# A change to a kernel

A Trainium2 kernel in Tile for eight cores. Each change is traced through the code before it is run; then its result is given, and at the end why.

## The inputs

From the reference program:

~~~python
kernel_name = 'mk_sandwich_d1_jaxref_r4_68d77b'
~~~

The reference program's inputs, by name, type and shape, before any split over the cores:

~~~text
L0_attn_x: bfloat16 [2, 4096, 256]
L0_attn_W_in: bfloat16 [256, 1024]
L0_attn_conv_w: bfloat16 [512, 1, 4]
L0_attn_conv_b: bfloat16 [512]
L0_attn_W_xproj: bfloat16 [512, 48]
L0_attn_W_dt: bfloat16 [16, 512]
L0_attn_b_dt: bfloat16 [512]
L0_attn_A_log: bfloat16 [512, 16]
L0_attn_D_skip: bfloat16 [512]
L0_attn_W_out: bfloat16 [512, 256]
L0_ffn_router: bfloat16 [256, 8]
L0_ffn_experts_gate: bfloat16 [8, 256, 128]
L0_ffn_experts_up: bfloat16 [8, 256, 128]
L0_ffn_experts_down: bfloat16 [8, 128, 256]
L0_ffn_shared_gate: bfloat16 [256, 256]
L0_ffn_shared_up: bfloat16 [256, 256]
L0_ffn_shared_down: bfloat16 [256, 256]
~~~

## The kernel

This version passes the check below. Parts that the changes do not touch are left out, as marked.

~~~python
import numpy as np
import concourse.bass as bass
import concourse.tile as tile
# ... lines 4 to 9 stand in the diff
ALU = mybir.AluOpType
AF = mybir.ActivationFunctionType
NCH = 4
# ... lines 13 to 20 stand in the diff
ENG = mybir.EngineType
def input_shard_spec():
    q = ("core_b", "hbm")
    return {
        "L0_attn_W_dt": (None, q),
# ... lines 26 to 29 left out
class Vt:
    def __init__(self, mk, tag=None, bufs=0):
        self.mk, self.tag, self.bufs = mk, tag, bufs
        self.t = mk() if tag is None and mk is not None else None
        self.alloc = tag is None
# ... lines 35 to 40 stand in the diff
    def __init__(self):
        self.ops = []
# ... lines 43 to 51 stand in the diff
        for v in o.vts:
            v.ops.append(o)
        for v in w:
            v.writers.append(o)
        deps.discard(o)
# ... lines 57 to 63 stand in the diff
        for o in left:
            o.nd = len(o.deps)
# ... lines 66 to 71 stand in the diff
            t = 0.0
            for v in o.vts:
                if not v.alloc:
                    q = tags.setdefault(v.tag, [])
                    if len(q) >= v.bufs:
                        for u in q[len(q) - v.bufs].ops:
                            if u.fin is None:
# ... lines 79 to 111 stand in the diff
                nleft -= 1
                for v in o.vts:
                    v.alloc = True
                continue
            for v in o.vts:
# ... lines 117 to 120 left out
            if e == "T":
                if o.keepwarm:
                    have = sum(k for tt, k in pe if tt > st - 3.41)
                    nd = max(0, min(3, -int(-(COLS - have - o.cols) // 512)))
# ... lines 125 to 148 left out
def kernel(tc, ins, outs):
    nc = tc.nc
    V, G, S, T, Y = nc.vector, nc.gpsimd, nc.scalar, nc.tensor, nc.sync
# ... lines 152 to 156 left out
    xd = [nc.dram_tensor(f"xd{c}", [96, 2, 8, 64], BF) for c in range(NCH)]
    db = nc.dram_tensor("db", [128, 8, 1024], BF)
    od = [nc.dram_tensor(f"od{c}", [8, 128, 512], BF) for c in range(NCH)]
    with ExitStack() as es:
# ... lines 161 to 172 left out
        uz_r = [uz2[c % 2] for c in range(NCH)]
        dg_r = [dg2[c % 2] for c in range(NCH)]
        yg_r = [const.tile([128, 8, TT], BF, name=f"ygr{c}") for c in range(NCH)]
        xt = [const.tile([128, 2, 256], BF, name=f"xt{c}") for c in range(NCH)]
# ... lines 177 to 179 left out
        ENGS = {"V": V, "G": G, "S": S}
        O = Sched()
        NS = 16 * NCH
        BB = (0, 1)
# ... lines 184 to 186 left out
        def W(shape, dt, name, bufs=2, pool=work, tag=None):
            tag = tag or name
            return Vt(lambda: pool.tile(shape, dt, name=name, tag=tag, bufs=bufs), (pool.name if hasattr(pool, "name") else id(pool), tag), bufs)
        def PG(shape, dt, name):
            return Vt(lambda: psg.tile(shape, dt, name=name, tag="g"), "psg", 2)
        def PD(shape, dt, name):
            return Vt(lambda: psd.tile(shape, dt, name=name, tag="dbu"), "psd", 2)
        def D(q, cost, dma, fn, r=(), w=(), key=0.0, after=()):
            return O(q, cost, fn, r, w, key, after, dma=dma)
        class Mark:
            def __init__(self):
                self.writers, self.ops, self.alloc = [], [], True
        XT = [Mark() for _ in range(NCH)]
# ... lines 200 to 213 left out
        D("G", .5, 1.5, lambda: G.dma_start(out=cw[:], in_=ins["L0_attn_conv_w"].rearrange("c o k -> (o c k)").partition_broadcast(128)), w=[cw], key=-101)
        def ctile(shape, dt, name):
            return C(lambda: const.tile(shape, dt, name=name))
        ident = ctile([128, 128], BF, "ident")
        zt = ctile([128, 1024], BF, "zt")
# ... lines 219 to 224 stand in the diff
        Ddiag = ctile([128, 128], BF, "Ddiag")
        al16 = ctile([128, 16], BF, "al16")
        cb16, cb32 = ctile([128, 4], BF, "cb16"), ctile([128, 4], F32, "cb32")
        bd16, bd32 = ctile([128, 1], BF, "bd16"), ctile([128, 1], F32, "bd32")
# ... lines 229 to 231 left out
        Wout = ctile([128, 4, 256], BF, "Wout")
        Wr = ctile([128, 2, 8], BF, "Wr")
        Wgu = ctile([128, 2, 2, 1280], BF, "Wgu")
        Wd = ctile([128, 10, 256], BF, "Wd")
        DBZ = Mark()
        def mkid():
            make_identity(nc, ident[:])
        O("G", 1.2, mkid, w=[ident], key=-100)
# ... lines 240 to 245 stand in the diff
        Gq = [
            D("G", .55, .1, lambda: G.dma_start(out=cb16[:], in_=ins["L0_attn_conv_b"].rearrange("(j p) -> p j", p=128)), w=[cb16], key=-100),
            D("G", .55, .1, lambda: G.dma_start(out=al16[:], in_=ins["L0_attn_A_log"][:, :]), w=[al16], key=-99),
            D("G", .55, .8, lambda: G.dma_start(out=Wz[:], in_=ins["L0_attn_W_in"][:, 512:1024].rearrange("(k p) c -> p k c", p=128)), w=[Wz], key=-69),
# ... lines 250 to 261 left out
            w4o = O({"V": .62, "G": 1.15}, 0, lambda e, i=i: ENGS[e].tensor_tensor(W4[:, i // 2, i % 2, :], W_in_sb[:, i % 2, 0:512], cw[:, :, i // 2], ALU.mult),
              r=[W_in_sb, cw], w=[W4], key=-70 + i)
# ... lines 264 to 267 left out
        D("G", .55, .1, lambda: G.dma_start(out=ds16[:], in_=ins["L0_attn_D_skip"].rearrange("(p o) -> p o", o=1)), w=[ds16], key=-50, after=[wm, w4o])
        O("V", .1, lambda: V.tensor_copy(cb32[:], cb16[:]), r=[cb16], w=[cb32], key=-68)
        for k0, s0 in ((0, 32), (32, 0), (64, 0)):
            O("V", .1, lambda k0=k0, s0=s0: V.tensor_copy(Wx96[:, :, k0:k0 + 16], Wx[:, :, s0:s0 + 16]), r=[Wx, Wx96], w=[Wx96], key=-60)
# ... lines 272 to 286 stand in the diff
            blk[w].append(o)
            return o
        class LN:
            def __init__(self, name, key, w, p=128):
                self.st = W([128, 2, 6], F32, name + "st", tag="lnst", bufs=6)
                self.mv = W([128, 2, 2], F32, name + "mv", tag="lnmv", bufs=6)
                self.rs = W([128, 2, 1], F32, name + "rs", tag="lnrs", bufs=6)
                self.nb = W([128, 2, 1], F32, name + "nb", tag="lnnb", bufs=6)
                self.key, self.w, self.p = key, w, p
            def stats(self, i, src, dep):
                p = self.p
                def f():
                    V.bn_stats(self.st[:p, i, :], src())
                    V.bn_aggr(self.mv[:p, i, :], self.st[:p, i, :])
                O("V", .44, f, r=dep, w=[self.st, self.mv], key=self.key)
            def rstd(self, i0=0, i1=2, nb=True):
                p = self.p
# ... lines 304 to 309 stand in the diff
                        G.tensor_tensor(self.rs[:p, i0:i1], self.rs[:p, i0:i1], mhalf[:p, i0:i1], ALU.pow)
                    return O("G", 1.0, pw, r=[self.mv, mhalf], w=[self.rs], key=self.key + .1)
# ... lines 312 to 321 stand in the diff
                    e = e or next(iter(engs))
                    if e == "V":
                        V.tensor_scalar(dst(), src(), self.mv[:p, i, 0:1], self.rs[:p, i, 0:1], ALU.subtract, ALU.mult)
                    elif e == "S":
                        S.activation(dst(), src(), AF.Identity, scale=self.rs[:p, i, 0:1], bias=self.nb[:p, i, 0:1])
                    else:
                        G.tensor_scalar(dst(), src(), self.rs[:p, i, 0:1], self.nb[:p, i, 0:1], ALU.mult, ALU.add)
                rr = list(r) + [self.mv, self.rs]
                if "S" in engs or "G" in engs:
                    rr.append(self.nb)
                return O(engs, 0, f, r=rr, w=w, key=self.key + .3 if key is None else key)
        haloT = ctile([128, 2, 48], BF, "haloT")
        cc = es.enter_context(tc.collective(
            replica_groups=[list(range(8))],
            shared_outs=[t[:] for t in uz2] + [t[:] for t in dg2] + [t[:] for t in yg_r] + [t[:] for t in xd] + [t[:] for t in od],
            sems=5 * NCH + 2))
        def send(i, dst, src, **kw):
            return i, dst, cc.remote_dma_broadcast_einops(dst, src, remote_sem=cc.sems[i], **kw)
        def recv(tok, **kw):
            i, dst, inc = tok
            cc.wait_inc(cc.sems[i], inc, acquire=[dst], **kw)
        ST = [dict() for _ in range(NCH)]
        def F_ln(c, k, w):
            st = ST[c]
            l = LN("l1", k, w)
            xn = W([128, 2, 256], BF, "xn")
            for b in BB:
# ... lines 349 to 355 stand in the diff
                    for b in BB:
                        T.transpose(tp[:, kk, b, :], xn[:, b, kk * 128:(kk + 1) * 128], ident[:])
            O("T", .35, trp, r=[xn, ident], w=[tp], key=k + .4)
            xnT = st["xnT"] = W([128, 2, 2, 2, 67], BF, "xnT")
            O({"S": .62, "V": .62} if c < 2 else {"S": .62, }, 0, lambda e="S": (S.copy if e == "S" else V.tensor_copy)(xnT[:].rearrange("p k b g t -> p (k b g) t")[:, :, 3:67],
                                                            tp[:].rearrange("p k b (g t) -> p (k b g) t", g=2)), r=[tp], w=[xnT], key=k + .5)
            O("V", .15, lambda: V.tensor_copy(xnT[:].rearrange("p k b g t -> p (k b) g t")[:, :, :, 0:3],
                                              haloT[:].rearrange("p k (b c g i) -> p (k b) c g i", b=2, c=NCH, g=2)[:, :, c]), r=[haloT], w=[xnT], key=k + .6)
        def F_proj(c, k, w, on):
# ... lines 365 to 367 left out
            xnT = st["xnT"]
            usv = lambda: us[:].rearrange("p (b j) w t -> p j w b t", b=2)
            for i in range(4):
                ww, jj = divmod(i, 2)
                kk = k + i * .3 + (.6 if i >= 2 else 0)
                ps = PG([128, 2, 2, 128], F32, "fps") if not (c == 0 and i < 2) else PD([128, 2, 2, 2, 128], F32, "fpd")
                pv = (lambda ps=ps: ps[:]) if not (c == 0 and i < 2) else (lambda ps=ps: ps[:, 0])
# ... lines 375 to 403 left out
        def F_x(c, k):
# ... lines 405 to 423 left out
            bs = W([128, 2, 4, 16], BF, "bs")
            O("S", .4, lambda: S.copy(xo[0:64], xp[0:64]), r=[xp], w=[xo], key=k + .1)
            O("V", .34, lambda: V.tensor_tensor(xo[64:96], xp[64:96], xo[32:64], ALU.subtract), r=[xp, xo], w=[xo], key=k + .3)
            O("V", .36, lambda: V.tensor_copy(xs[:], xo[:].unsqueeze(2).to_broadcast([96, 2, 4, 128])), r=[xo], w=[xs], key=k + .35)
            O("S", .3, lambda: S.copy(bs[:], pb[:].unsqueeze(2).to_broadcast([128, 2, 4, 16])), r=[pb], w=[bs], key=k + .2)
            DB = st["DB"] = Mark()
            prev = ST[c - 1]["sd"] if c else None
# ... lines 431 to 437 left out
        def F_send(c, k, gate, dgate=()):
            st = ST[c]
            XD, UZ, DG = st["XD"], st["UZ"], st["DG"] = Mark(), Mark(), [Mark(), Mark()]
# ... lines 441 to 444 left out
            dts = st["dts"] = W([48, CH], BF, "dts", bufs=1)
# ... lines 446 to 448 left out
            da = list(gate)
            if c == 0:
                dchk = W([48, 1], BF, "dchk", bufs=1)
                da.append(O("G", .1, lambda: G.tensor_copy(dchk[:], dts[:, 0:1]), r=[dts], w=[dchk], key=k + .2))
            for nh in range(2):
                hs = slice(nh * 512, nh * 512 + 512)
                if c == 0:
                    da.append(st["sd"]) if nh else None
                    st["sd"] = D("G", .1, 2.95, lambda hs=hs, nh=nh: recv(send(21 if nh else 4, dg_r[c][:, :, hs], db[:, :, hs], rearrange="R p S f -> S p R f")),
                                 r=[st["DBH"][nh]], w=[DG[nh]], key=k + .3, after=list(da))
# ... lines 459 to 465 stand in the diff
            dl = st["delta"] = W([128, CH], F32, "delta")
            v = W([128, 8, 128], BF, "v", bufs=1)
            for hf in range(2):
                sl = slice(hf * 512, hf * 512 + 512)
                dp = PG([128, 512], F32, "dp")
                O("T", .27, lambda dp=dp, sl=sl: T.matmul(dp[:], Wdt[:], st["dts"][:, sl], start=True, stop=True), r=[st["dts"], Wdt], w=[dp], key=k, after=[on])
                B(.62, lambda dp=dp, sl=sl: S.activation(dl[:, sl], dp[:], AF.Softplus, bias=bd32[:, 0:1]), w, on, r=[dp, bd32], wr=[dl], key=k + .1)
                O({"V": .62} if c == 0 else {"G": 1.1}, 0,
                  lambda e="V" if c == 0 else "G", sl=sl, hf=hf: ENGS[e].tensor_tensor(v[:, :, hf * 64:hf * 64 + 64], dl[:, sl].rearrange("p (r t) -> p r t", r=8),
                                                              uz_r[c][:, :, hf * 64:hf * 64 + 64], ALU.mult), r=[dl, st["UZ"]], w=[v], key=k + 1)
            vp = PG([128, 8, 128], BF, "vp")
            def tr():
                for r in range(8):
                    T.transpose(vp[:, r, :], v[:, r, :], ident[:])
            O("T", .53, tr, r=[v], w=[vp], key=k + 1.5)
# ... lines 481 to 494 stand in the diff
                if n % 2 == 0:
# ... lines 496 to 506 stand in the diff
                        T.matmul(dp[:, 0, :], ident[:], zt[:, 0:512], start=True, stop=True)
                    dgv = dg_r[c][:].rearrange("p r (h t n) -> p r h n t", h=2, n=8)
                    for r in range(8):
                        for g in range(2):
                            T.matmul(dp[:, g, r * 64:r * 64 + 64], vT[g * 64:g * 64 + 64, r, :],
                                     dgv[g * 64:g * 64 + 64, r, n // 8, n % 8, :], start=True, stop=True)
                fo = O("T", .28, fill, r=[vT, st["DG"][n // 8]], w=[dp], key=s - 2)
                fo.crit, fo.keepwarm, fo.cols = True, True, 512
# ... lines 515 to 575 stand in the diff
                    for q in range(2):
                        T.matmul(lg[:, b, :], xT[:, q, b, :], Wr[:, q, :], start=(q == 0), stop=(q == 1))
            O("T", .25, ml, r=[xT, Wr], w=[lg], key=k + 2.2)
            m8, nm = W([128, 2, 8], F32, "m8"), W([128, 2], F32, "nm")
            lgs, ex, sm = W([128, 2, 8], F32, "lgs"), W([128, 2, 8], F32, "ex"), W([128, 2], F32, "sm")
            rc, co = W([128, 2], F32, "rc"), W([128, 2, 8], F32, "co")
            st["co"] = co
            def rt():
# ... lines 584 to 595 stand in the diff
                    V.scalar_tensor_tensor(co[:, b, :], lgs[:, b, :], m8[:, b, 1:2], ex[:, b, :], ALU.is_ge, ALU.mult)
                for b in BB:
                    V.tensor_scalar(co[:, b, :], co[:, b, :], rc[:, b:b + 1], None, ALU.mult)
            O("V", .45, rco, r=[ex, sm, lgs, m8], w=[co, rc], key=k + 2.6)
        def P_gate(c, k, w, on):
            st = ST[c]
            xT = st["xT"]
            tail = c == NCH - 1
            for b in BB:
                st["sg", b] = W([128, 1280], BF, "sg")
# ... lines 606 to 612 stand in the diff
                    sg = st["sg", b]
                    gv = (lambda gp=gp, b=b, fn=fn: gp[:, b, 0:fn]) if tail else (lambda gp=gp, fn=fn: gp[:, 0:fn])
                    kk = k + .2 * (b * 3 + fi)
                    def mg(gv=gv, b=b, f0=f0, fn=fn):
# ... lines 617 to 620 left out
        def P_up(c, k, kb=1.0):
            st = ST[c]
            tail = c == NCH - 1
            xT, co = st["xT"], st["co"]
            for b in BB:
                sg = st["sg", b]
                ups = []
# ... lines 628 to 634 stand in the diff
                            T.matmul(up[:, 0:fn], xT[:, q, b, :], Wgu[:, 1, q, f0:f0 + fn], start=(q == 0), stop=(q == 1))
                    O("T", .53 * fn / 512, mu, r=[xT, Wgu, co, sg], w=[up], key=kk + .2 * fi)
                uc = W([128, 512], BF, "ffu", bufs=2)
                H = st["H", b] = [Mark(), Mark(), Mark()]
# ... lines 639 to 647 left out
                O("V", .35, lambda sg=sg, uc=uc: V.tensor_tensor(sg[:, 512:1024], sg[:, 512:1024], uc[:], ALU.mult), r=[sg, uc], w=[H[1]], key=kk + .6)
                O("V", .35, lambda sg=sg, up=ups[2]: V.tensor_tensor(sg[:, 1024:1280], sg[:, 1024:1280], up[:, 0:256], ALU.mult), r=[sg, ups[2]], w=[H[2]], key=kk + .5)
        def P_dn(c, k, kb=1.0):
            st = ST[c]
            tail = c == NCH - 1
            ff = st["ff"] = W([128, 2, 256], F32, "ff", bufs=1)
            for b in BB:
# ... lines 655 to 699 stand in the diff
                                                                 in_=od[c][:, g * 64:g * 64 + 64, b * 256:(b + 1) * 256]), r=[OD], key=k + 3)
        for i in range(WARM):
            wt = PD([128, 2, 512], F32, "wt")
            def warm(wt=wt):
# ... lines 704 to 710 stand in the diff
        lh.stats(0, lambda: xh[:, :], [XH])
        lh.rstd(0, 1, nb=False)
        O("V", .1, lambda: V.tensor_tensor(lh.rs[:48, 0], lh.rs[:48, 0], hmask[:, 0:1], ALU.mult), r=[lh.rs, HM], w=[lh.rs], key=-78.8)
        xnh = ctile([48, 256], BF, "xnh")
# ... lines 715 to 720 left out
        O("V", .2, lambda: V.tensor_copy(haloT[:], hps[:]), r=[hps], w=[haloT], key=-78.4)
# ... lines 722 to 724 left out
        O("V", .1, lambda: V.tensor_scalar(Aneg[:], Aneg[:], -1.0, None, ALU.mult), r=[Aneg], w=[Aneg], key=-10)
# ... lines 726 to 732 left out
        expon[0] = tab(EXPSET, -4, list(blk[PB]))
        F_x(1, -30)
        load_late([ST[0]["sd"]])
        load_x(2, 1.2)
# ... lines 737 to 778 stand in the diff
~~~

## The check

Each version is built for the chip and then run in the instruction-level simulator with its race detector on. The run must end, and the outputs must be finite and agree with the reference within bounds. A version can fail by a data race, a semaphore race, a deadlock, NaN or inf, wrong values, a read of memory that it has not written, or a refusal by the build. The simulator fills memory that was never written with NaN and refuses most reads of bytes that still belong to an earlier tile. Tile gives a tile its slot at its first write; tiles of one tag take their slots in the order in which the code first writes them, while other ready work may be reordered; a deadlock over slots is found when the kernel is built.

## Change 1, to the kernel above

~~~diff
--- before.py
+++ after.py
@@ -4,6 +4,7 @@
 from concourse import mybir
 from concourse.masks import make_identity
 from concourse.expressions import smax
+from collections import defaultdict
 from contextlib import ExitStack
 BF = mybir.dt.bfloat16
 F32 = mybir.dt.float32
@@ -13,8 +14,10 @@
 CH = 1024
 TT = 128
 EPS = 1e-5
+EO = (0, 1, 2, 3, 8, 9, 4, 5, 6, 7)
 DAB = 8
 TOL = 0.3
+DELTA = 0.15
 COLS = 3500
 WARM = 26
 LAT = 0.12
@@ -35,6 +38,11 @@
         self.ops, self.writers = [], []
     def __getitem__(self, k):
         return self.t[k]
+class Half:
+    def __init__(self, v, b):
+        self.v, self.b = v, b
+    def __getitem__(self, k):
+        return self.v.t[:, self.b][k]
 class Op:
     pass
 class Sched:
@@ -43,9 +51,13 @@
     def __call__(self, eng, cost, fn, r=(), w=(), key=0.0, after=(), dma=0.0, lat=0.0):
         o = Op()
         o.alts = eng if isinstance(eng, dict) else {eng: cost}
+        o.pen, o.prev = {}, None
+        o.tset, o.settab, o.lock = None, None, 0
         o.crit, o.keepwarm, o.warm, o.cols = False, False, False, None
         o.fn, o.key, o.dma, o.lat, o.fin, o.users = fn, key, dma, lat, None, []
-        o.vts = list(dict.fromkeys(list(r) + list(w)))
+        r = [v.v if isinstance(v, Half) else v for v in r]
+        w = [v.v if isinstance(v, Half) else v for v in w]
+        o.vts = list(dict.fromkeys(r + w))
         deps = set(a for a in after if a is not None)
         for v in r:
             deps.update(v.writers)
@@ -57,7 +69,7 @@
         o.deps = deps
         self.ops.append(o)
         return o
-    def run(self, weight=0.3):
+    def run(self):
         free, tags = {}, {}
         dmafree = 0.0
         left = list(self.ops)
@@ -66,6 +78,9 @@
         for o in left:
             for d in o.deps:
                 d.users.append(o)
+            if o.prev is not None:
+                o.nd += 1
+                o.prev.users.append(o)
         ready = [o for o in left if o.nd == 0]
         nleft = len(left)
         def slot(o):
@@ -79,33 +94,42 @@
                                 return None
                             t = max(t, u.fin + LAT)
             return t
-        pe, started = [], False
+        pe, started, cur, lock = [], False, None, 0
         while nleft:
             best, cand, crit = {}, [], {}
             for o in ready:
+                if o.tset is not None and o.tset != cur or o.settab and lock:
+                    continue
                 t = slot(o)
                 if t is None:
                     continue
                 for d in o.deps:
                     t = max(t, d.fin + LAT)
-                emin = min(max(t, free.get(e, 0.0)) + c for e, c in o.alts.items())
+                emin = min(max(t, free.get(e, 0.0)) + c + o.pen.get(e, 0.0) for e, c in o.alts.items())
                 for e, c in o.alts.items():
                     st = max(t, free.get(e, 0.0))
-                    if st + c > emin + 0.6:
+                    if st + c + o.pen.get(e, 0.0) > emin + 0.6:
                         continue
                     cand.append((e, st, o, c))
                     if o.crit:
                         crit[e] = min(crit.get(e, 1e9), st)
+            cand = [q for q in cand if q[2].crit or q[1] + q[3] <= crit.get(q[0], 1e9) + TOL]
+            emn = {}
+            for e, st, o, c in cand:
+                emn[e] = min(emn.get(e, 1e9), st)
             for e, st, o, c in cand:
                 if not o.crit and st + c > crit.get(e, 1e9) + TOL:
                     continue
-                sc = (st + weight * o.key, o.key)
-                if e not in best or sc < best[e][0]:
+                sc = (o.key, st)
+                if st <= emn[e] + DELTA and (e not in best or sc < best[e][0]):
                     best[e] = (sc, st, o, c)
             assert best, [(o.fn, o.key) for o in ready]
             e, (sc, st, o, c) = min(best.items(), key=lambda kv: kv[1][1])
             if o.keepwarm:
                 started = True
+            if o.settab:
+                cur = o.settab
+            lock += o.lock
             if o.warm and started:
                 ready.remove(o)
                 o.fin, o.st = st, st
@@ -219,6 +243,7 @@
         Wdt = ctile([48, 128], BF, "Wdt")
         mhalf = ctile([128, 2, 1], F32, "mhalf")
         epst = ctile([128, 1], F32, "epst")
+        efull = ctile([128, 2, 8], F32, "efull")
         Wx96 = ctile([128, 4, 96], BF, "Wx96")
         W4 = ctile([128, 4, 2, 512], BF, "W4")
         Aneg = ctile([128, 16], F32, "Aneg")
@@ -240,6 +265,7 @@
         O("V", .3, lambda: V.memset(zt[:], 0.0), w=[zt], key=-100)
         O("V", .1, lambda: V.memset(epst[:], EPS), w=[epst], key=-100)
         O("V", .1, lambda: V.memset(mhalf[:], -0.5), w=[mhalf], key=-99)
+        O("V", .1, lambda: V.memset(efull[:], float(np.e)), w=[efull], key=-1)
         wm = O("V", .1, lambda: V.memset(Wdt[:], 0.0), w=[Wdt], key=-99)
         O("V", .1, lambda: V.memset(Wx96[:], 0.0), w=[Wx96], key=-99)
         D("Y", .4, 6.0, lambda: Y.dma_start(out=db[:], in_=zt[:].unsqueeze(1).to_broadcast([128, 8, 1024])), r=[zt], w=[DBZ], key=-90)
@@ -272,15 +298,19 @@
         O("V", .1, lambda: V.tensor_copy(bd32[:], bd16[:]), r=[bd16], w=[bd32], key=-30)
         O("V", .1, lambda: V.tensor_copy(ds32[:], ds16[:]), r=[ds16], w=[ds32], key=-29)
         O("V", .1, lambda: V.tensor_scalar(Ddiag[:], ident[:], ds32[:, 0:1], None, ALU.mult), r=[ds32, ident], w=[Ddiag], key=-28)
-        win = [[] for _ in range(NCH + 3)]
-        blk = [[] for _ in range(NCH + 3)]
+        win, blk = defaultdict(list), defaultdict(list)
         expon, blkon = {}, {}
         EXPSET, SILUSET, SPSET = "natural_log_exp_and_others", "silu_and_others", "softplus"
         def tab(name, key, after):
-            return O("S", 1.28, lambda: S.preload_act_table_set(name), key=key, after=after)
+            o = O("S", 1.28, lambda: S.preload_act_table_set(name), key=key, after=after)
+            o.settab = name
+            return o
         def A(cost, fn, w, **kw):
-            o = O("S", cost, fn, after=list(kw.pop("after", ())) + [expon.get(w)], w=kw.pop("wr", ()), **kw)
-            win[w].append(o)
+            hold = w is not None and w != "any"
+            o = O("S", cost, fn, after=list(kw.pop("after", ())) + ([expon.get(w)] if hold else []), w=kw.pop("wr", ()), **kw)
+            o.tset = EXPSET
+            if hold:
+                win[w].append(o)
             return o
         def B(cost, fn, w, on, **kw):
             o = O("S", cost, fn, after=list(kw.pop("after", ())) + [on], w=kw.pop("wr", ()), **kw)
@@ -304,6 +334,10 @@
                 def f():
                     S.activation(self.rs[:p, i0:i1], self.mv[:p, i0:i1, 1:2], AF.Ln, bias=epst[:p, 0:1])
                     S.activation(self.rs[:p, i0:i1], self.rs[:p, i0:i1], AF.Exp, scale=-0.5)
+                if self.w == "G":
+                    def pv():
+                        G.tensor_scalar(self.rs[:p, i0:i1], self.mv[:p, i0:i1, 1:2], EPS, -0.5, ALU.add, ALU.pow)
+                    return O("G", .8, pv, r=[self.mv], w=[self.rs], key=self.key + .1)
                 if self.w is None:
                     def pw():
                         G.tensor_scalar(self.rs[:p, i0:i1], self.mv[:p, i0:i1, 1:2], EPS, None, ALU.add)
@@ -312,10 +346,14 @@
                 o = A(.5, f, self.w, r=[self.mv, epst], wr=[self.rs], key=self.key + .1)
                 if nb:
                     def g():
-                        for i in range(i0, i1):
-                            G.tensor_scalar(self.nb[:, i], self.mv[:, i, 0:1], self.rs[:, i, 0:1], -1.0, ALU.mult, ALU.mult)
-                    O("G", .3, g, r=[self.mv, self.rs], w=[self.nb], key=self.key + .2)
+                        V.scalar_tensor_tensor(self.nb[:, i0:i1], self.mv[:, i0:i1, 0:1], -1.0, self.rs[:, i0:i1], ALU.mult, ALU.mult)
+                    O("V", .08, g, r=[self.mv, self.rs], w=[self.nb], key=self.key + .2)
                 return o
+            def cent(self, i, dst, src, r, w):
+                return O("V", .34, lambda: V.tensor_scalar(dst(), src(), self.mv[:self.p, i, 0:1], None, ALU.subtract), r=list(r) + [self.mv], w=w, key=self.key + .2)
+            def scale_add(self, i, dst, src, add, r, w, after=()):
+                return O("V", .34, lambda: V.scalar_tensor_tensor(dst(), src(), self.rs[:self.p, i, 0:1], add(), ALU.mult, ALU.add), r=list(r) + [self.rs], w=w,
+                         key=self.key + .3, after=after)
             def apply(self, engs, i, dst, src, r, w, key=None):
                 p = self.p
                 def f(e=None):
@@ -349,7 +387,7 @@
                 l.stats(b, lambda b=b: xt[c][:, b, :], [XT[c]])
             l.rstd(nb=c >= 2)
             for b in BB:
-                l.apply({"V": .3} if c < 2 else {"G": .53, "S": .5}, b, lambda b=b: xn[:, b, :], lambda b=b: xt[c][:, b, :], [XT[c]], [xn])
+                l.apply({"V": .3} if c < 2 else {"S": .5}, b, lambda b=b: xn[:, b, :], lambda b=b: xt[c][:, b, :], [XT[c]], [xn])
             tp = PG([128, 2, 2, 128], BF, "tp")
             def trp():
                 for kk in range(2):
@@ -459,7 +497,7 @@
                     st["sd"].lat = .6
             if c:
                 st["sd"] = D("G", .1, 5.9, lambda: recv(send(5 * c + 4, dg_r[c][:], db[:], rearrange="R p S f -> S p R f")),
-                             r=[st["DB"]], w=DG, key=k + .3, after=da)
+                             r=[st["DB"], dts], w=DG, key=k + 1, after=da)
                 st["sd"].lat = .6
         def D_sp(c, k, w, on):
             st = ST[c]
@@ -481,14 +519,23 @@
             vT = st["vT"] = W([128, 8, 128], BF, "vT")
             O({"S": 1.05, "V": 1.1} if c == 0 else {"S": 1.05}, 0, lambda e="S": (S.copy if e == "S" else V.tensor_copy)(vT[:], vp[:]), r=[vp], w=[vT], key=k + 1.7)
         EXPO, CT, DA, DP, HP, HC, YA, HL = {}, {}, {}, {}, {}, {}, {}, {}
+        HM_, CL, EX = {}, [None], [None]
+        def E_chunk(c, n0, n1, w):
+            dl = ST[c]["delta"]
+            for n in range(n0, n1):
+                dA = DA[16 * c + n] = W([128, CH], F32, "dA", bufs=DAB)
+                A(1.06, lambda dA=dA, n=n: S.activation(dA[:], dl[:], AF.Exp, scale=Aneg[:, n:n + 1]), w, r=[dl, Aneg], wr=[dA], key=16 * c + n - 12)
+                O.ops[-1].prev, EX[0] = EX[0], O.ops[-1]
         def S_chunk(c):
             st = ST[c]
-            dl, vT, w = st["delta"], st["vT"], c
+            vT = st["vT"]
             yp = st["yp"] = Vt(lambda: psy.tile([128, 2, 512], F32, name="yp"), "yp", 1)
             hl = HL[c] = W([128, 16], BF, "hls")
+            hm = HM_[c] = [Mark() for _ in range(8)]
             def dskip():
                 for hf in BB:
                     T.matmul(yp[:, hf, :], Ddiag[:], uz_r[c][:, :, hf * 64:hf * 64 + 64], start=True, stop=False)
+            YA = []
             ya = O("T", .53, dskip, r=[st["UZ"], Ddiag], w=[yp], key=16 * c + 1)
             for n in range(16):
                 s = 16 * c + n
@@ -496,11 +543,11 @@
                     ct = CT[s // 2] = W([128, 2, CH], BF, "Cbc", bufs=3, pool=big)
                     if s == 0:
                         O("G", .1, lambda ct=ct: G.memset(ct[:, 0, 0:2], 0.0), w=[ct], key=-20, after=[ST[0]["sd"]])
-                    D("Y", .4, 1.6, lambda ct=ct, n=n: Y.dma_start(out=ct[:], in_=xd[c][n:n + 2].rearrange("n g r t -> n (g r t)").partition_broadcast(128)),
+                    cl = D("Y", .4, 1.6, lambda ct=ct, n=n: Y.dma_start(out=ct[:], in_=xd[c][n:n + 2].rearrange("n g r t -> n (g r t)").partition_broadcast(128)),
                       r=[st["XD"], ct], w=[ct], key=s - 3.5, after=[ST[0]["sd"]] if c == 0 else [])
+                    cl.prev, CL[0] = CL[0], cl
                     h = HP[s // 2] = W([128, 2, CH], BF, "h", bufs=3, pool=big)
-                dA = W([128, CH], F32, "dA", bufs=DAB)
-                A(1.06, lambda dA=dA, n=n: S.activation(dA[:], dl[:], AF.Exp, scale=Aneg[:, n:n + 1]), w, r=[dl, Aneg], wr=[dA], key=s - 3)
+                dA = DA[s]
                 dp = PD([128, 2, 512], F32, "dbu")
                 def fill(nd=0, dp=dp, n=n):
                     for m in range(nd):
@@ -515,61 +562,117 @@
                 hlp = HL.get(c - 1)
                 O("V", 2.24, lambda h=h, dA=dA, dp=dp, n=n: V.tensor_tensor_scan(
                     h[:, n % 2, :], dA[:], dp[:].rearrange("p g f -> p (g f)"), 0.0 if c == 0 else hlp[:, n:n + 1], ALU.mult, ALU.add),
-                  r=[dA, dp] + ([hlp] if hlp else []), w=[h], key=s)
+                  r=[dA, dp] + ([HM_[c - 1][n // 2]] if hlp else []), w=[h], key=s)
+                if hlp:
+                    O.ops[-1].vts.append(hlp)
+                    hlp.ops.append(O.ops[-1])
                 hc = W([128, CH], BF, "hc", bufs=3)
-                O({"V": .62} if s == NS - 1 else {"G": 2.1, "V": .62} if s == NS - 2 else {"G": 2.1}, 0,
-                  lambda e="V" if s == NS - 1 else "G", hc=hc, h=h, ct=ct, n=n: ENGS[e].tensor_tensor(hc[:], h[:, n % 2, :], ct[:, n % 2, :], ALU.mult),
-                  r=[h, ct], w=[hc], key=s + .1)
+                if s == NS - 1:
+                    for g in BB:
+                        ho = O("V", .34, lambda g=g, hc=hc, h=h, ct=ct, n=n: V.tensor_tensor(hc[:, g * 512:(g + 1) * 512], h[:, n % 2, g * 512:(g + 1) * 512],
+                                                                                      ct[:, n % 2, g * 512:(g + 1) * 512], ALU.mult), r=[h, ct], key=-100)
+                        ho.vts.append(hc)
+                        ya = O("T", .27, lambda g=g, hc=hc: T.matmul(yp[:, g, :], ident[:], hc[:, g * 512:(g + 1) * 512], start=False, stop=True), r=[], key=-100, after=[ya, ho])
+                        ya.vts += [hc, yp]
+                        YA.append(ya)
+                    break
+                O({"G": 2.1, "V": .62}, 0, lambda e, hc=hc, h=h, ct=ct, n=n: ENGS[e].tensor_tensor(hc[:], h[:, n % 2, :], ct[:, n % 2, :], ALU.mult),
+                  r=[h, ct], w=[hc], key=s + .1 if s < NS - 2 else -100).pen = {"V": 0.0 if s >= NS - 2 else 5.0}
                 if n % 2 and c < NCH - 1:
-                    O({"G": .15, "S": .25}, 0, lambda e, h=h, n=n: (S.copy if e == "S" else G.tensor_copy)(hl[:, n - 1:n + 1], h[:, :, CH - 1]), r=[h], w=[hl], key=s + .5)
+                    O("S", .12, lambda h=h, n=n: S.copy(hl[:, n - 1:n + 1], h[:, :, CH - 1]), r=[h], w=[hm[n // 2]], key=s - 30)
+                    O.ops[-1].vts.append(hl)
+                    hl.ops.append(O.ops[-1])
                 def yacc(hc=hc, n=n):
                     for hf in BB:
                         T.matmul(yp[:, hf, :], ident[:], hc[:, hf * 512:(hf + 1) * 512], start=False, stop=(n == 15))
-                ya = O("T", .53, yacc, r=[hc], w=[yp], key=s + 1, after=[ya])
+                ya = O("T", .53, yacc, r=[hc], w=[yp], key=s + 1 if s < NS - 3 else -100, after=[ya])
             yg = W([128, 8, 128], BF, "yg", bufs=1)
-            k = 16 * c + 17
+            k = 16 * c + 9 if c < NCH - 1 else -100
             for g in BB:
                 O("V", .62, lambda g=g: V.tensor_tensor(yg[:, :, g * 64:g * 64 + 64], yp[:, g].rearrange("p (r t) -> p r t", r=8),
-                                                   uz_r[c][:, :, 128 + g * 64:192 + g * 64], ALU.mult), r=[yp, st["UZ"]], w=[yg], key=k)
+                                                   uz_r[c][:, :, 128 + g * 64:192 + g * 64], ALU.mult), r=[st["UZ"]] + ([] if YA else [yp]), w=[yg], key=k, after=YA[g:g + 1])
+                if YA:
+                    O.ops[-1].vts.append(yp)
             YS, YR = Mark(), Mark()
             st["YR"] = YR
             def sy():
                 st["ytok"] = send(5 * c + 2, yg_r[c][:], yg[:], rearrange="R p S t -> S p R t")
-            D("G", .1, .75, sy, r=[yg], w=[YS], key=k + .1).lat = 1.5
+            st["sy"] = D("G", .1, .75, sy, r=[yg], w=[YS], key=k + .1)
+            st["sy"].lat = 1.5
             st["yw"] = O("G", .1, lambda: recv(st["ytok"], block_collective=c < NCH - 1), r=[YS], w=[YR], key=k + .2)
         def P_a(c, k, w):
             st = ST[c]
             tail = c == NCH - 1
-            op = PG([128, 2, 256], F32, "op")
+            op = (PD if tail else PG)([128, 2, 256], F32, "op")
             def mo(b):
                 for q in range(4):
                     T.matmul(op[:, b, :], yg_r[c][:, b * 4 + q, :], Wout[:, q, :], start=(q == 0), stop=(q == 3))
+            if tail:
+                x1 = st["x1"] = W([128, 2, 256], F32, "x1")
+                xn2 = W([128, 2, 256], BF, "xn2", bufs=1)
+                xc = W([128, 2, 256], F32, "xc", bufs=1)
+                MO, X1, XN = ([Mark(), Mark()] for _ in range(3))
+                st["XN"] = XN
+                l2 = [LN("l2", k + b, w) for b in BB]
+                l3 = [LN("l3", k + b + 2, w) for b in BB]
+                for b in BB:
+                    O("T", .53, lambda b=b: mo(b), r=[st["YR"], Wout], w=[MO[b]], key=k).vts.append(op)
+                    op.ops.append(O.ops[-1])
+                for b in BB:
+                    l2[b].stats(b, lambda b=b: op[:, b, :], [MO[b]])
+                    op.ops.append(O.ops[-1])
+                    l2[b].rstd(b, b + 1, nb=False)
+                    oc = l2[b].cent(b, lambda b=b: xc[:, b, :], lambda b=b: op[:, b, :], [MO[b]], [])
+                    oc.vts.append(xc)
+                    op.ops.append(oc)
+                    oa = l2[b].scale_add(b, lambda b=b: x1[:, b, :], lambda b=b: xc[:, b, :], lambda b=b: xt[c][:, b, :], [XT[c]], [X1[b]], after=[oc])
+                    oa.vts += [xc, x1]
+                    x1.writers.append(oa)
+                    l3[b].stats(b, lambda b=b: x1[:, b, :], [X1[b]])
+                    st["l3r", b] = l3[b].rstd(b, b + 1, nb=False)
+                    l3[b].apply({"V": .34}, b, lambda b=b: xn2[:, b, :], lambda b=b: x1[:, b, :], [X1[b]], [XN[b]]).vts.append(xn2)
+                st["xn2"] = xn2
+                return
             for b in BB:
                 O("T", .53, lambda b=b: mo(b), r=[st["YR"], Wout], w=[op], key=k)
+                O.ops[-1].tset, O.ops[-1].lock = EXPSET, 1
             l2 = LN("l2", k + .5, w)
             for b in BB:
                 l2.stats(b, lambda b=b: op[:, b, :], [op])
-            l2.rstd(nb=not tail)
+            st["l2r"] = l2.rstd(nb=True)
+            st["l2r"].lock = -2
             x1 = st["x1"] = W([128, 2, 256], F32, "x1")
             for b in BB:
-                l2.apply({"V": .34} if tail else {"S": .5}, b, lambda b=b: x1[:, b, :], lambda b=b: op[:, b, :], [op], [x1])
-            for b in BB:
-                O({"V": .34} if tail else {"G": .65}, 0, lambda e="V" if tail else "G", b=b: ENGS[e].tensor_tensor(x1[:, b, :], x1[:, b, :], xt[c][:, b, :], ALU.add), r=[x1, XT[c]], w=[x1], key=k + 1)
+                l2.apply({"S": .5}, b, lambda b=b: x1[:, b, :], lambda b=b: op[:, b, :], [op], [x1])
+            for b in BB:
+                O("G", .65, lambda b=b: G.tensor_tensor(x1[:, b, :], x1[:, b, :], xt[c][:, b, :], ALU.add), r=[x1, XT[c]], w=[x1], key=k + 1)
             l3 = LN("l3", k + 1.5, w)
             xn2 = W([128, 2, 256], BF, "xn2", bufs=1)
             for b in BB:
                 l3.stats(b, lambda b=b: x1[:, b, :], [x1])
-            l3.rstd(nb=not tail)
-            for b in BB:
-                l3.apply({"V": .34} if tail else {"S": .5, "G": .53}, b, lambda b=b: xn2[:, b, :], lambda b=b: x1[:, b, :], [x1], [xn2])
+            l3.rstd(nb=True)
+            for b in BB:
+                l3.apply({"S": .5}, b, lambda b=b: xn2[:, b, :], lambda b=b: x1[:, b, :], [x1], [xn2])
+            st["xn2"] = xn2
+        def P_b(c, k, w):
+            st = ST[c]
+            xn2 = st["xn2"]
+            tail = c == NCH - 1
+            xT = st["xT"] = W([128, 2, 2, 128], BF, "xT", bufs=1)
             tp = PG([128, 2, 2, 128], BF, "tp2")
-            def tr():
-                for q in range(2):
-                    for b in BB:
-                        T.transpose(tp[:, q, b, :], xn2[:, b, q * 128:(q + 1) * 128], ident[:])
-            O("T", .35, tr, r=[xn2], w=[tp], key=k + 2)
-            xT = st["xT"] = W([128, 2, 2, 128], BF, "xT", bufs=1)
-            O("S", .62, lambda: S.copy(xT[:], tp[:]), r=[tp], w=[xT], key=k + 2.1)
+            for bs in ((0,), (1,)) if tail else (BB,):
+                def tr(bs=bs):
+                    for q in range(2):
+                        for b in bs:
+                            T.transpose(tp[:, q, b, :], xn2[:, b, q * 128:(q + 1) * 128], ident[:])
+                tro = O("T", .17 * len(bs), tr, r=[st["XN"][bs[0]]] if tail else [xn2], w=[tp], key=k + 2)
+                if tail:
+                    tro.vts.append(xn2)
+                    tpo = O("S" if bs[0] == 0 else "V", .41, lambda e=S.copy if bs[0] == 0 else V.tensor_copy, b=bs[0]: e(xT[:, :, b, :], tp[:, :, b, :]), w=[xT], key=k + 2.1, after=[tro])
+                    tpo.vts.append(tp)
+                    tp.ops.append(tpo)
+                else:
+                    O("S", .62, lambda: S.copy(xT[:], tp[:]), r=[tp], w=[xT], key=k + 2.1)
             lg = PG([128, 2, 8], F32, "lg")
             def ml():
                 for b in BB:
@@ -584,12 +687,23 @@
                 V.tensor_copy(lgs[:], lg[:])
                 for b in BB:
                     V.max(m8[:, b, :], lgs[:, b, :])
-                V.tensor_scalar(nm[:].unsqueeze(2), m8[:, :, 0:1], -1.0, None, ALU.mult)
-            O("V", .4, rt, r=[lg], w=[lgs, m8, nm], key=k + 2.3)
+                if tail:
+                    for b in BB:
+                        V.tensor_scalar(sh[:, b, :], lgs[:, b, :], m8[:, b, 0:1], None, ALU.subtract)
+                else:
+                    V.tensor_scalar(nm[:].unsqueeze(2), m8[:, :, 0:1], -1.0, None, ALU.mult)
+            if tail:
+                sh = W([128, 2, 8], F32, "sh", bufs=1)
+                O("V", .5, rt, r=[lg], w=[lgs, m8, sh], key=k + 2.3)
+                O("G", .7, lambda: G.tensor_tensor(ex[:], efull[:], sh[:], ALU.pow), r=[efull, sh], w=[ex], key=k + 2.4)
+                O("V", .1, lambda: V.tensor_reduce(sm[:], ex[:], mybir.AxisListType.X, ALU.add), r=[ex], w=[sm], key=k + 2.5)
+            else:
+                O("V", .4, rt, r=[lg], w=[lgs, m8, nm], key=k + 2.3)
             def rx():
                 for b in BB:
                     S.activation(ex[:, b, :], lgs[:, b, :], AF.Exp, bias=nm[:, b:b + 1], accum_out=sm[:, b:b + 1])
-            A(.6, rx, w, r=[lgs, nm], wr=[ex, sm], key=k + 2.4)
+            if not tail:
+                st["rx"] = A(.6, rx, w, r=[lgs, nm], wr=[ex, sm], key=k + 2.4)
             def rco():
                 V.reciprocal(rc[:], sm[:])
                 for b in BB:
@@ -606,7 +720,7 @@
             for fi in range(3):
                 f0, fn = FG[fi]
                 if tail:
-                    gp = PD([128, 2, 512], F32, "gpt")
+                    gp = PD([128, 2, 512], F32, "gpt") if fi < 2 else PG([128, 2, 256], F32, "gpu")
                 for b in BB:
                     if not tail:
                         gp = PG([128, 512], F32, "gp")
@@ -628,7 +742,16 @@
                 kk = k + b * kb
                 for fi in range(3):
                     f0, fn = FG[fi]
-                    up = PG([128, 512], F32, "up")
+                    if not tail:
+                        up = PG([128, 512], F32, "up")
+                    elif fi < 2:
+                        if b == 0:
+                            st["ut", fi] = PD([128, 2, 512], F32, "upt")
+                        up = Half(st["ut", fi], b)
+                    else:
+                        if b == 0:
+                            st["ut", fi] = PG([128, 2, 256], F32, "upu")
+                        up = Half(st["ut", fi], b)
                     ups.append(up)
                     def mu(up=up, b=b, f0=f0, fn=fn):
                         for q in range(2):
@@ -655,45 +778,67 @@
                 sg, H = st["sg", b], st["H", b]
                 kk = k + b * kb
                 hT = W([128, 10, 128], BF, "hT", bufs=2)
-                for e0 in (0, 5):
-                    hp = PG([128, 5, 128], BF, "hp")
-                    def th(hp=hp, sg=sg, e0=e0):
-                        for e in range(5):
-                            T.transpose(hp[:, e, :], sg[:, (e0 + e) * 128:(e0 + e + 1) * 128], ident[:])
-                    O("T", .33, th, r=[sg] + (H[:2] if e0 == 0 else H[1:]), w=[hp], key=kk + .1 * (e0 == 5))
-                    O({"S": .73, "V": .74} if tail else {"S": .73}, 0, lambda e="S", hT=hT, hp=hp, e0=e0: (S.copy if e == "S" else V.tensor_copy)(hT[:, e0:e0 + 5, :], hp[:]), r=[hp], w=[hT], key=kk + .2)
+                hpt = PD([128, 10, 128], BF, "hpt") if tail else None
+                for e0, e1 in ((0, 6), (6, 10)):
+                    hp = hpt if tail else PG([128, 6, 128], BF, "hp")
+                    o0 = 0 if tail else e0
+                    def th(hp=hp, sg=sg, e0=e0, e1=e1, o0=o0):
+                        for e in range(e0, e1):
+                            T.transpose(hp[:, e - o0, :], sg[:, EO[e] * 128:(EO[e] + 1) * 128], ident[:])
+                    tho = O("T", .067 * (e1 - e0), th, r=[sg] + ([H[0], H[2]] if e0 == 0 else [H[1]]), w=[hp], key=kk + .1 * (e0 != 0))
+                    cp = O({"S": .2 + .106 * (e1 - e0), "V": .2 + .106 * (e1 - e0)} if tail else {"S": .2 + .106 * (e1 - e0)}, 0,
+                           lambda e="S", hT=hT, hp=hp, e0=e0, e1=e1, o0=o0: (S.copy if e == "S" else V.tensor_copy)(hT[:, e0:e1, :], hp[:, e0 - o0:e1 - o0, :]),
+                           r=[] if tail else [hp], w=[hT], key=kk + .2, after=[tho])
+                    if tail:
+                        cp.vts.append(hp)
+                        hp.ops.append(cp)
                 fo = PG([128, 256], F32, "fo")
                 pm = []
                 for e0 in (0, 5):
                     def dn(fo=fo, hT=hT, e0=e0):
                         for e in range(e0, e0 + 5):
-                            T.matmul(fo[:], hT[:, e, :], Wd[:, e, :], start=(e == 0), stop=(e == 9))
+                            T.matmul(fo[:], hT[:, e, :], Wd[:, EO[e], :], start=(e == 0), stop=(e == 9))
                     pm = [O("T", .67, dn, r=[hT, Wd], w=[fo], key=kk + .4, after=pm)]
-                O("S", .4, lambda fo=fo, b=b: S.copy(ff[:, b, :], fo[:]), r=[fo], w=[ff], key=kk + .6)
+                st["fo", b] = fo
+                if not tail:
+                    O("S", .4, lambda fo=fo, b=b: S.copy(ff[:, b, :], fo[:]), r=[fo], w=[ff], key=kk + .6)
         def P_fin(c, k, w):
             st = ST[c]
             tail = c == NCH - 1
             ff, x1 = st["ff"], st["x1"]
             l4 = LN("l4", k, w)
-            for b in BB:
-                l4.stats(b, lambda b=b: ff[:, b, :], [ff])
-            l4.rstd(nb=not tail)
+            src = (lambda b: st["fo", b][:]) if tail else (lambda b: ff[:, b, :])
+            dep = (lambda b: st["fo", b]) if tail else (lambda b: ff)
+            if not tail:
+                for b in BB:
+                    l4.stats(b, lambda b=b: src(b), [dep(b)])
+                st["l4r"] = l4.rstd(nb=True)
             ob = W([128, 2, 256], BF, "ob")
             OD = Mark()
             for b in BB:
-                oa = l4.apply({"V": .2} if tail else {"G": .53, "S": .5}, b, lambda b=b: ff[:, b, :], lambda b=b: ff[:, b, :], [ff], [])
-                oa = O({"V": .34} if tail else {"G": .65}, 0, lambda e="V" if tail else "G", b=b: ENGS[e].tensor_tensor(ob[:, b, :], ff[:, b, :], x1[:, b, :], ALU.add),
-                       r=[ff, x1], w=[ob], key=k + 1, after=[oa])
+                if tail:
+                    l4 = LN("l4", k + b, "G")
+                    l4.stats(b, lambda b=b: src(b), [dep(b)])
+                    l4.rstd(b, b + 1, nb=False)
+                    oc = l4.cent(b, lambda b=b: ff[:, b, :], lambda b=b: src(b), [dep(b)], [])
+                    oc.vts.append(ff)
+                    oa = l4.scale_add(b, lambda b=b: ob[:, b, :], lambda b=b: ff[:, b, :], lambda b=b: x1[:, b, :], [x1], [], after=[oc])
+                    oa.vts += [ff, ob]
+                else:
+                    oa = l4.apply({"S": .5}, b, lambda b=b: ff[:, b, :], lambda b=b: src(b), [dep(b)], [])
+                    O("G", .65, lambda b=b: G.tensor_tensor(ob[:, b, :], ff[:, b, :], x1[:, b, :], ALU.add), r=[ff, x1], w=[ob], key=k + 1, after=[oa])
                 if tail:
                     OD = Mark()
                     so = dg2[0][:, :, b * 256:(b + 1) * 256]
-                    D("G", .1, 1.5, lambda b=b, so=so: recv(send(18 if b == 0 else 20, so, ob[:, b, :], repeat="R p f -> S p R f")), r=[ob], w=[OD], key=k + 2).lat = 1
+                    D("G", .1, 1.5, lambda b=b, so=so: recv(send(18 if b == 0 else 20, so, ob[:, b, :], repeat="R p f -> S p R f")), w=[OD], key=k + 2, after=[oa]).lat = 1
+                    O.ops[-1].vts.append(ob)
                     for g in BB:
                         D("Y", .4, .8, lambda b=b, g=g, so=so: Y.dma_start(
                             out=out[b, c * CH + g * 512:c * CH + (g + 1) * 512, :].rearrange("(r t) d -> t r d", r=8),
                             in_=so[g * 64:g * 64 + 64]), r=[OD], key=k + 3)
             if not tail:
-                D("G", .1, 2.9, lambda: recv(send(5 * c + 3, od[c][:], ob[:].rearrange("p b d -> p (b d)"), repeat="R p f -> S R p f")), r=[ob], w=[OD], key=k + 2).lat = 1
+                D("G", .1, 2.9, lambda: recv(send(5 * c + 3, od[c][:], ob[:].rearrange("p b d -> p (b d)"), repeat="R p f -> S R p f")), r=[ob], w=[OD], key=k + 2,
+                  after=[ST[NCH - 1]["sy"]] if c >= 1 else []).lat = 1
                 for b in BB:
                     for g in range(2):
                         D("Y", .55, 1.6, lambda b=b, g=g: Y.dma_start(out=out[b, c * CH + g * 512:c * CH + (g + 1) * 512, :].rearrange("(r t) d -> r t d", r=8),
@@ -704,7 +849,7 @@
                 for q in range(2):
                     T.matmul(wt[:, q, :], ident[:], zt[:, 0:512], start=True, stop=True)
             O("T", .86 if i < 5 else .52, warm, r=[ident, zt], w=[wt], key=-5).warm = True
-        PW, PB = NCH + 1, NCH + 1
+        PW, PB = "p", "p"
         eon = tab(EXPSET, -110, [])
         expon[PW] = eon
         lh = LN("lh", -79, PW, p=48)
@@ -737,42 +882,43 @@
         load_x(3, 1.3)
         for c in range(NCH):
             k0 = 16 * c
+            E_chunk(c, 0, 16, "any")
             S_chunk(c)
+            q0 = k0 - 8
             if c >= 1:
-                P_a(c - 1, k0 + 5, c)
+                P_a(c - 1, q0 - 14, "any")
             if c >= 2:
-                P_up(c - 2, k0 - 2)
-                P_dn(c - 2, k0)
-                P_fin(c - 2, k0 + 4, c)
+                P_up(c - 2, q0 - 2)
+                P_dn(c - 2, q0)
+                P_fin(c - 2, q0 + 4, "any")
             if c + 1 < NCH:
-                F_send(c + 1, k0 + (5 if c else 0), [ST[c - 1]["yw"]] if c else [])
+                F_send(c + 1, q0 + (5 if c else 0), [ST[c - 1]["yw"]] if c else [])
             if c + 2 < NCH:
-                F_ln(c + 2, k0 + 3, c)
-            won = list(win[c])
-            sp = sl = None
+                F_ln(c + 2, q0 + 3, "any")
             if c + 1 < NCH:
-                sp = tab(SPSET, k0 + 10, won)
-                D_sp(c + 1, k0 + 10, c, sp)
-                won = list(blk[c])
-            if c + 2 < NCH or c >= 1:
-                sl = tab(SILUSET, k0 + 10.5, won)
+                sp = tab(SPSET, k0 + 12, ST[c + 1]["dts"].writers + (ST[c + 2]["xnT"].writers if c + 2 < NCH else []))
+                D_sp(c + 1, q0 + 10, c, sp)
                 if c + 2 < NCH:
-                    F_proj(c + 2, k0 + 11, c, sl)
-                if c >= 1:
-                    P_gate(c - 1, k0 + 11.5, c, sl)
-            expon[c + 1] = tab(EXPSET, k0 + 12, won + blk[c])
-            if c + 2 < NCH:
-                F_x(c + 2, k0 + 13)
+                    sl = tab(SILUSET, q0 + 10, list(blk[c]))
+                    F_proj(c + 2, q0 + 11, c, sl)
+                expa = tab(EXPSET, q0, list(blk[c]))
+                if c + 2 < NCH:
+                    F_x(c + 2, q0 + 13)
+            if c >= 1:
+                P_b(c - 1, q0 - 14, "any")
+                sl = tab(SILUSET, k0 + 12, [ST[c - 1]["rx"]] + ([expa] if c + 1 < NCH else []))
+                P_gate(c - 1, q0 + 11.5, (c, "g"), sl)
+                tab(EXPSET, q0, list(blk[c, "g"]))
         a, z = NCH - 2, NCH - 1
         k0 = NS
         P_up(a, k0 - 2)
         P_dn(a, k0)
-        P_fin(a, k0 + 4, NCH)
-        P_a(z, k0 + 5, NCH)
-        sl = tab(SILUSET, k0 + 6, list(win[NCH]))
-        P_gate(z, k0 + 7, NCH, sl)
-        P_up(z, k0 + 8)
-        P_dn(z, k0 + 9)
-        expon[NCH + 2] = tab(EXPSET, k0 + 9, [sl] + blk[NCH])
-        P_fin(z, k0 + 10, NCH + 2)
+        P_fin(a, k0 + 4, "any")
+        P_a(z, -90, "any")
+        sl = tab(SILUSET, k0 + 6, [ST[a]["l4r"], ST[z]["l3r", 0], ST[z]["l3r", 1]])
+        P_b(z, -85, NCH)
+        P_gate(z, -80, NCH, sl)
+        P_up(z, -79)
+        P_dn(z, -78)
+        P_fin(z, -76, "any")
         O.run()
~~~

### Trace

1. Inventory.
   - Hunks 1-6: `EO`, `DELTA`, `Half`, op fields `pen/prev/tset/settab/lock`, a new selection rule in `run`.
   - Hunks 7-8: `efull`, set to e.
   - Hunk 9: `tab` and `A` carry a table name; `win`/`blk` become defaultdicts.
   - LN: a GpSimd `pow` path, `nb` on Vector, `cent`, `scale_add`.
   - F_ln engines change; the chunk `sd` send also reads `dts`.
   - `E_chunk` makes tag `dA` (8 slots). S_chunk gets per-pair marks `hm`, a split last `hc`, and `YA`.
   - P_a is split into P_a and P_b, with a tail form using `xc`, `MO`, `X1`, `XN`.
   - The tail router uses `pow`; gate/up/down use tiles `gpu`, `upt`, `upu`, `hpt` and order `EO`.
   - P_fin tail is per half; the `od` send waits for `sy`; the main loop is reordered.

2. Can the kernel's own scheduler stall (`assert best`)? `o.nd` is `len(deps)`, plus one when `prev` is set, and `prev.users` gets the op, so each count is matched by one release. The first filter keeps `q[2].crit` ops, so an engine with a critical candidate is not emptied by it. `lock` goes 1, 2 with the two `mo` ops, and `l2r.lock = -2` returns it to 0. Those `mo` ops and `l2r` have `tset = EXPSET`; while the lock is positive no `settab` op runs, so the set that `l2r` needs stays. No cycle.

3. Do the table loads cross? For c=1, `sp` waits for `dts` of chunk 2, `sl` for `blk[1]`, `expa` for all of `blk[1]`. The gate's `sl` waits for `rx` and `expa`, and the closing `tab(EXPSET...)` for `blk[1,"g"]`. For c=2, `sp` waits for `dts` of chunk 3, whose F_send is gated by `ST[1]["yw"]`, hence by every Exp of chunk 1. No explicit edge holds it behind the c=1 gate block, only time and keys (28 against 44). The last `sl` waits for `l4r` of chunk 2 and both `l3r` of chunk 3. The tail's later norms use `"G"` and its router `pow`, so no Exp is left behind the final Silu load. The explicit loads look consistent.

4. `dA`: made in `E_chunk` before `S_chunk`, in the order n=0..15. `prev` through `EX[0]` carries the order over chunks, so s=16 follows s=15. At s=8 the slot test looks at the ops of `dA` 0, which include its scan, added when S_chunk builds it. `run` starts after all are built, so scan 0 comes first. `DA[s]` is the tile that exponent n wrote.

5. Halo state. The copy at odd n writes `hl[:, n-1:n+1]` and marks `hm[n // 2]`; the scan of the next chunk reads `hlp[:, n:n+1]` after `HM_[c - 1][n // 2]`. For n=0 that is pair 0, written at n=1; n=7 is pair 3; n=15 is pair 7. Both ops are added to `hl.ops`, so the slot bookkeeping sees them. `HL[3]` has no writer, and nothing reads it.

6. Last step, s=63. `ho` g=0 fills columns 0:512 of `hc`, and the matmul into `yp[:, 0, :]` follows by `after=[ya, ho]`, where `ya` is n=14's. Then g=1. Each bank gets one stop. The `yg` multiply of g waits for `YA[g]`, in its own bank: `yp` is [128,2,512] fp32, two 2 KiB banks. These ops are not in `hc.ops` or `yp.ops`; does a later tile slip in? Chunk 3 is the last of both tags, so none follows. The local `YA` list shadows the outer dict, which no printed line reads.

7. P_a tail. `op` is [128,2,256] fp32, 2 KiB, one bank. `mo(0)` stops before `mo(1)` starts, so a cleared written-bit costs nothing: per the Trainium skill's PSUM page a start clears bits, not data. Vector reading half 0 while TensorE writes half 1 shares a bank; Tile's bank tracking orders that pair. `l2[b]` writes `mv[:, b]` and `rstd(b, b+1)` reads only that column. `cent` writes `xc[:, b]`, `scale_add` follows by `after=[oc]`, and `x1.writers.append(oa)` serves P_fin. XN marks guard `xn2` before its transpose.

8. P_b tail. Halves of `tp2` go to `tp[:, q, b, :]`, 256 B aligned runs. Copies write `xT[:, :, b]` with w=[xT], after `tro`. `sh` is bound before `run` calls `rt`. `ex = efull ** sh`, base e, sh at most 0: finite. All are fp32 SBUF operands, so GpSimd touches no PSUM. `sm` is reduced over the last axis of [128,2,8] into [128,2] fp32. `rco` reads `ex, sm, lgs, m8`, all written.

9. GpSimd norm: `tensor_scalar(..., EPS, -0.5, ALU.add, ALU.pow)` gives (var+eps)^-0.5. The older path used a tensor exponent, with the same ALU op on the same engine. The Trainium skill does not say whether an immediate exponent is barred; no printed line bars it.

10. `Half`: `self.v.t[:, self.b][k]` with k = `[:, 0:fn]` gives the [128, fn] piece, and the Op constructor unwraps it to the Vt. `upt` is two banks, one per b. `upu` holds b=0 and b=1 in one 2 KiB bank; the q loop of one b ends before the other begins, as `mu` is a single op, so accumulation holds. `gpu` is the same if its elided `mg` body has the same loop; its lines are left out.

11. Slots in the tail. `psd`: gpt0, gpt1, upt0, upt1, hpt0, hpt1. Could hpt0 come before upt1? It needs H[0] and H[2] only, so yes. upt1 then takes upt0's slot, whose b=1 matmul waits on gates, not on upt1. hpt0's second part waits on upt1. No cycle. `psg` holds `fo` until `cent`, which is Vector work.

12. `EO`: positions 0..5 are blocks 0,1,2,3,8,9, from H[0] (0:512) and H[2] (1024:1280); positions 6..9 are 4..7, from H[1]. `Wd[:, EO[e], :]` uses the same order, so sums agree. `hpt` is 2560 B: e=8 starts at byte 2048, exactly a bank edge, so no transpose straddles. Non-tail `hp` is 1536 B.

13. Sends. `od` of chunks 1 and 2 wait for `sy` of chunk 3, which S_chunk(3) made earlier in the same trip. Every core has the same GpSimd order, so no cross-core cycle appears. `ob` of chunk 3 takes chunk 1's slot after its send. The tail overwrite of `dg2[0]` follows `yw` of chunk 3, reached only when every peer has sent chunk 3's y and so finished chunk 2's reads. Semaphores 3, 8, 13, 17-21 stay distinct.

14. Space grows by `xc` (2 KiB a slot), `efull` and `sh` (64 B each); the total cannot be formed from printed lines.

15. Weighing: no certain fault was found. The riskiest new accesses are the shared-bank tail tiles, closed by sequential groups and Tile's bank ordering, and the unpinned table order of step 3, which keys and data dependences keep. The immediate `pow` and unseen lines leave some doubt. The forecast is a pass.

Verdict before the run: it passes the check (chance of passing: 75 in 100).

### Result

The version was refused by the build.

~~~text
AssertionError: tensor_scalar on nc.gpsimd: op0=add and op1=pow must each be one of bypass, add, subtract, mult, max, min, is_equal, is_gt, is_ge, is_le, is_lt, the Pool engine's TENSOR_SCALAR op set (neuron-cc: NCC_IXCG966 "Instruction engine check failed (Pool)"; a bit-vector op pair is a Vector-engine-only form there, NCC_IBIR766). not_equal and the bit-vector ops run on nc.vector.tensor_scalar; divide, pow, mod and abs_max on neither engine's tensor_scalar
~~~

## Trying a fix

The message says that a GpSimd `tensor_scalar` takes op0 and op1 only from a listed set, and `pow` is not in it; it also rules out `pow` in Vector's `tensor_scalar`. The call is in the change's new `self.w == "G"` branch of `rstd`, whose `pv` passes `EPS, -0.5, ALU.add, ALU.pow`. Only `LN("l4", k + b, "G")` in the tail of `P_fin` selects it, once per half. The repair tried here is to supply (var + EPS)^-0.5 on GpSimd without a scalar `pow` and, with no further table load, without the Exp table, since the Silu set is loaded by then. The older `self.w is None` branch does so: a lone add, then `tensor_tensor` with `mhalf` as exponent. The other printed `pow`, `efull` with `sh`, is already a `tensor_tensor`; no other printed `tensor_scalar` uses `pow`.

~~~diff
--- before.py
+++ after.py
@@ -337,6 +337,7 @@
                 if self.w == "G":
                     def pv():
-                        G.tensor_scalar(self.rs[:p, i0:i1], self.mv[:p, i0:i1, 1:2], EPS, -0.5, ALU.add, ALU.pow)
-                    return O("G", .8, pv, r=[self.mv], w=[self.rs], key=self.key + .1)
+                        G.tensor_scalar(self.rs[:p, i0:i1], self.mv[:p, i0:i1, 1:2], EPS, None, ALU.add)
+                        G.tensor_tensor(self.rs[:p, i0:i1], self.rs[:p, i0:i1], mhalf[:p, i0:i1], ALU.pow)
+                    return O("G", 1.0, pv, r=[self.mv, mhalf], w=[self.rs], key=self.key + .1)
                 if self.w is None:
                     def pw():
~~~

Both instructions have forms that the passing kernel already prints, and `mhalf` [128, 2, 1] has a column for each half, so the refusal should go. Both work on the same SBUF partitions and Tile orders the second after the first. No tile is added. The cost of 1.0 can shift the kernel's own scheduling only at the tail. What remains is a second fault behind the refusal: a race, slot order in the tail, or a table-set mismatch. Chance of passing: 77 in 100.

The patched version passed the check.

The run confirms that the build accepts the split form and that the version passes the check; it was not run on a chip. The patch cures the fault. It gives up the fusion: each of the two tail calls is now two GpSimd instructions instead of one, and nothing else of the change is taken back. Passing `None` for `"G"` in `P_fin` would mend it too, since the `self.w is None` branch holds the same pair.

## Why change 1 failed

The deciding rule comes from the message: which operations are allowed depends on the instruction form as well as on the engine, and the builder tests each of the two operations of a Pool `tensor_scalar` by itself. The test is made when `O.run()` calls `pv`. Before the change the tail's norms took their Ln and Exp from ScalarE through `A`, and the only printed `pow` was a `tensor_tensor`, so no `tensor_scalar` carried one.

On a chip. The build refuses this version, so no program exists and nothing reaches a chip.

The trace in hindsight. Step 9 went wrong. It quoted the right line, then closed it with "no printed line bars it", and leaned on the older path having "the same ALU op on the same engine". That assumed that an operation legal in `tensor_tensor` is legal as `op1` of `tensor_scalar`. The doubt was also framed around the immediate exponent, whereas the message bars the operation in that instruction form.

The kernel hinted at it: the existing `pw` uses `G.tensor_scalar(..., EPS, None, ALU.add)`, then a separate `G.tensor_tensor(..., mhalf[:p, i0:i1], ALU.pow)`. That does not prove the rule, but it marks the fused form as new and unproven.

Step 8's `pow` is a `tensor_tensor` and passes in the patched version. Step 11 left out of its `psd` list the tail's `op`, which `(PD if tail else PG)` puts there; nothing shows harm from that. Step 1 misnumbers the hunks: the selection rule is hunk 7, `efull` is hunks 8 and 9, and `tab` and `A` are hunk 10.

Step 13 has two harmless slips. `P_fin(a, k0 + 4, "any")`, which makes the `od` send of chunk 2, comes after the loop, so `sy` was made "earlier in the same trip" for chunk 1 only. For chunk 3 `block_collective=c < NCH - 1` is false, so `yw` only declares the expected count and holds no engine. What makes the tail send wait is that `ob` is computed from reads of `yg_r[3]`, the buffer that this wait acquires.

The trace named no second fault, and the run of the patched version showed none.

To carry over. When a change gives a Pool `tensor_scalar` a new operation, for example by fusing a `tensor_scalar` and a `tensor_tensor` into one, check each of `op0` and `op1` against the set allowed for that instruction on that engine. An operation proven in `tensor_tensor`, as `pow` is here, is not thereby allowed in `tensor_scalar`.
